# A change to a kernel

A Trainium2 kernel in raw Bass. Each change is traced through the code before it is run; then its result is given, and at the end why.

## The inputs

From the reference program:

~~~python
kernel_name = 'mk_conv_attn_hybrid_d4_conv_nchw512_r4_bdd4ac'
~~~

The reference program's inputs, by name, type and shape:

~~~text
x: float32 [2, 128, 16, 16]
L0_conv_wq: float32 [16, 128]
L0_conv_bq: float32 [16]
L0_conv_wk: float32 [16, 128]
L0_conv_bk: float32 [16]
L0_conv_wv: float32 [128, 128]
L0_conv_bv: float32 [128]
L0_conv_gamma_pos: float32 [1]
L0_conv_gamma_chan: float32 [1]
L0_conv_alpha: float32 [1]
L0_conv_beta: float32 [1]
L1_conv_weight: float32 [128, 128, 3, 3]
L1_conv_bias: float32 [128]
L1_conv_mask_weight: float32 [128]
L1_conv_filter: float32 [128, 1]
L2_attn_W_Q: float32 [128, 128]
L2_attn_b_Q: float32 [128]
L2_attn_W_K: float32 [128, 128]
L2_attn_b_K: float32 [128]
L2_attn_W_V: float32 [128, 128]
L2_attn_b_V: float32 [128]
L2_attn_W_O: float32 [128, 128]
L2_attn_b_O: float32 [128]
L2_ffn_Wr: float32 [8, 128]
L2_ffn_br: float32 [8]
L2_ffn_W1: float32 [8, 128, 256]
L2_ffn_b1: float32 [8, 256]
L2_ffn_W2: float32 [8, 256, 128]
L2_ffn_b2: float32 [8, 128]
L3_attn_l_in_w: float32 [384, 128]
L3_attn_l_in_b: float32 [384]
L3_attn_l_out_w: float32 [128, 128]
L3_attn_l_out_b: float32 [128]
L3_attn_g_in_w: float32 [384, 128]
L3_attn_g_in_b: float32 [384]
L3_attn_g_out_w: float32 [128, 128]
L3_attn_g_out_b: float32 [128]
L3_attn_ffn_w1: float32 [512, 128]
L3_attn_ffn_b1: float32 [512]
L3_attn_ffn_w2: float32 [128, 512]
L3_attn_ffn_b2: float32 [128]
L3_attn_ln1_g: float32 [128]
L3_attn_ln1_b: float32 [128]
L3_attn_ln2_g: float32 [128]
L3_attn_ln2_b: float32 [128]
L3_ffn_gate_w: float32 [128, 16]
L3_ffn_routing_bias: float32 [16]
L3_ffn_w1: float32 [16, 128, 1365]
L3_ffn_w2: float32 [16, 128, 1365]
L3_ffn_w3: float32 [16, 1365, 128]
L3_ffn_sw1: float32 [128, 1365]
L3_ffn_sw2: float32 [128, 1365]
L3_ffn_sw3: float32 [1365, 128]
~~~

## The kernel

This version passes the check below. Parts that the changes do not touch are left out, as marked.

~~~python
from contextlib import ExitStack
import concourse.bass as bass
from concourse import mybir
F32 = mybir.dt.float32
BF16 = mybir.dt.bfloat16
F32R = mybir.dt.float32r
ALU = mybir.AluOpType
ACT = mybir.ActivationFunctionType
AX = mybir.AxisListType
C = 128
B = 2
SIDE = 16
PIX = SIDE * SIDE
N = B * PIX
NT = N // 128
C8 = C // 8
GROUP = 4
HEADS, HD = 8, 16
# ... lines 19 to 31 left out
WINDOW = 5
# ... lines 33 to 41 left out
L3_COLS = [("g_in", 3 * C), ("l_in", 3 * C), ("g_out", 2 * C), ("l_out", 2 * C), ("ffn1", FF), ("ffn2", FT * C),
           ("g_bq", 2), ("l_bq", 2), ("g_bk", 1), ("l_bk", 1), ("ffn_b1", FT), ("gate", E3)]
ROWS = [("bv", C), ("bV", C), ("bO", C), ("br", E2), ("g_bv", C), ("l_bv", C), ("g_out_b", C), ("l_out_b", C), ("ffn_b2", C), ("ln1_g", C), ("ln1_b", C),
# ... lines 45 to 55 left out
LN_ATT2, LN_FFN2, LN_ATT3, LN_MID3, LN_END3, LN_FFN3 = range(6)
# ... lines 57 to 60 left out
WARM_NORM = {LN_ATT2: 10, LN_FFN2: 18, LN_ATT3: 12, LN_MID3: 16, LN_FFN3: 30}
WARM_COPY = 1
def turn_of(k):
    return k - (k > LN_END3)
WINDOWS = [(0, 0, 128 - WINDOW), (128 - 2 * WINDOW, 128 - WINDOW, 128 + WINDOW), (128, 128 + WINDOW, PIX)]
EDGE_Q, EDGE_K = 2 * WINDOW, 4 * WINDOW
EDGE = EDGE_Q * HEADS
ROWS4 = 4
UNITS = []
for _b in range(B):
    UNITS += [("g", _b, 0), ("g", _b, 1), ("e", _b, 1), ("l", _b, 0), ("l", _b, 2)]
# ... lines 72 to 88 stand in the diff
def build(nc, x_in, conv_w, taps_w, att_w, experts2_w, b2_w, l3_w, rows_w, sw1_in, sw2_in, sw3_in, w1_in, w2_in, w3_in, out):
    with ExitStack() as ctx:
        sems = {}
        def sem(name):
            if name not in sems:
                sems[name] = ctx.enter_context(nc.semaphore(name))
            return sems[name]
        def sb(name, shape, dt=F32):
            return ctx.enter_context(nc.sbuf_tensor(name, shape, dt))
        ROOM = 13312
# ... lines 99 to 113 left out
        bank = [ctx.enter_context(nc.psum_tensor(f"bank{i}", [128, 512], F32)) for i in range(8)]
# ... lines 115 to 126 left out
        def c3(name):
            a, n = L3_AT[name]
            return l3[:, a:a + n]
        def row(name, mid=None):
            a, n = ROW_AT[name]
            r = rows[:, a:a + n]
            return r if mid is None else r.unsqueeze(1).broadcast_to([128, mid, n])
        ident = sb("ident", [128, 128])
        ident_bf = sb("ident_bf", [128, 128], BF16)
        band = sb("band", [128, 128], BF16)
        edge_band = sb("edge_band", [128, EDGE_K], BF16)
# ... lines 138 to 140 left out
        head_mask = sb("head_mask", [128, HEADS])
        pair_mask = sb("pair_mask", [128, 2])
        den_row = sb("den_row", [128, 4])
        ramp = sb("ramp", [128, SIDE])
        before = sb("before", [128, E3, E3])
# ... lines 146 to 187 left out
        u3 = sb("u3", [128, NT, C])
# ... lines 189 to 197 left out
        nothing = sb("nothing", [1, 1])
# ... lines 199 to 230 left out
        q3 = [[room("keys", [128, N]) for half in range(2)] for s in "gl"]
# ... lines 232 to 237 left out
        p3T = room("keys", [128, TURN_SLOTS, 512])
        o3 = sb("o3", [128, 2, 512])
        rd3 = sb("rd3", [128, 16])
        rd3_wide = sb("rd3_wide", [128, 4, 4, 32])
        ob3 = sb("ob3", [128, B, 2, 2, PIX])
# ... lines 243 to 254 left out
        count = sb("count", [128, E3])
# ... lines 256 to 274 left out
        spread = sb("spread", [128, 2, N], F32R)
# ... lines 276 to 281 left out
        def _(sp):
# ... lines 283 to 305 left out
            def load_chunk(p, k, always=False):
# ... lines 307 to 317 left out
                with sp.If(other < 1):
                    sp.sem_inc(sem(f"w1_in{p}"), 16)
                    sp.sem_inc(sem(f"w2_in{p}"), 16)
                    sp.sem_inc(sem(f"w3_in{p}"), 32)
# ... lines 322 to 333 left out
        def _(pool):
# ... lines 335 to 397 left out
        def _(pe):
# ... lines 399 to 404 left out
            pe.sem_inc(sem("expert2_mm"), CREDIT)
            pe.sem_inc(sem("down_mm"), 1)
            pe.sem_inc(sem("scatter_mm"), 1)
            pe.sem_inc(sem("spread_mm"), 1)
# ... lines 409 to 480 left out
            def ln_transpose(k, b, spare):
                keep_warm(spare, WARM_NORM[k])
                for t in range(NT):
                    pe.wait_ge(sem("y_ready"), NT * turn_of(k) + t + 1)
                    tr(bank[b + t // 2][:, 128 * (t % 2):128 * (t % 2) + 128], y[k][:, t, :], ident[:]).then_inc(sem("yT_mm"), 1)
# ... lines 486 to 504 left out
            for t in range(NT):
                pe.wait_ge(sem("kqb_ready"), t // 2 + 1)
                last = mm(bank[1][:, 128 * t:128 * t + 128], kqb[:, t // 2, :], ident[:], start=False,
# ... lines 508 to 510 left out
            for b in range(B):
                pe.wait_ge(sem("ek_ready"), b + 1)
                for t in range(2):
                    last = tr(bank[3][:, (2 * b + t) * 128:(2 * b + t) * 128 + 128], ek[:, b, 128 * t:128 * t + 128],
                              ident[:])
# ... lines 516 to 525 left out
            for t in range(NT):
                last = tr(bank[3][:, 128 * t:128 * t + 128], eq[:, t, :], ident[:])
# ... lines 528 to 530 left out
            for t in range(NT):
                last = mm(bank[4][:, HEADS * t:HEADS * t + HEADS], eqT[:, 128 * t:128 * t + 128], ksum[:, t // 2, :],
# ... lines 533 to 539 left out
            for t in range(NT):
                last = mm(bank[7][:, 128 * t:128 * t + 128],
                          rden2[:, t, :, :].rearrange("p h c -> p (h c)"), ident[:],
# ... lines 543 to 559 left out
            def hidden2(i, p):
# ... lines 561 to 563 left out
                for half in range(2):
                    mm(bank[4 + 2 * (p % 2) + half][:, :], ew2[p][:, C * half:C * half + C], yt[:],
                       start=True, stop=True).then_inc(sem("hidden2_mm"), 1)
            def output2(i, p):
                e = STEPS2 * i + p
                pe.wait_ge(sem("y2_added"), e + 1)
                for half in range(2):
                    pe.wait_ge(sem("h2_ready"), 2 * CREDIT + 2 * e + half + 1)
                    for t in range(NT):
                        last = mm(bank[2 + p % 2][:, 128 * t:128 * t + 128],
                                  h2[:, 2 * (p % 2) + half, 128 * t:128 * t + 128],
                                  ew2[p][:, 2 * C + C * half:3 * C + C * half],
                                  start=(half == 0 and t == 0), stop=(half == 1 and t == NT - 1),
# ... lines 577 to 585 left out
            for t in range(NT):
                last = tr(bank[0][0:E2, 128 * t:128 * t + 128], comb2[:, t, :], ident[:])
# ... lines 588 to 594 left out
            ln_transpose(LN_ATT3, 2, spare=0)
            pe.wait_ge(sem("l3_in"), 16)
            yt = yT[LN_ATT3]
            def queries_keys(s):
                w = c3(("g_in", "l_in")[s])
                images_product(bank[5 + 2 * s], w[:, C:2 * C], LN_ATT3).then_inc(sem("k3_mm"), 1)
                mm(bank[4 + 2 * s][:, :], w[:, 0:C], yt[:], start=True, stop=True).then_inc(sem("q3_mm"), 1)
            def global_values():
                pe.wait_ge(sem("k3_ready"), 1)
                for t in range(NT):
                    last = mm(bank[5][:, 128 * t:128 * t + 128], yt[:, 128 * t:128 * t + 128], c3("g_in")[:, 2 * C:3 * C],
# ... lines 606 to 612 stand in the diff
                        last = mm(bank[6 + b][:, 128 * w:128 * w + 128], yt[:, b * PIX + start:b * PIX + start + 128],
                                  c3("l_in")[:, 2 * C:3 * C], start=True, stop=True)
                last.then_inc(sem("vl_mm"), 1)
            def scores(u):
                kind, b, t = UNITS[u]
                if u:
                    pe.wait_ge(sem("exp3"), PART_AT[u])
                if kind == "e":
                    start = b * PIX + WINDOWS[t][0]
                    pe.wait_ge(sem("q_edge_ready"), 1)
                    mm(bank[0][0:EDGE, 0:EDGE_K], q_edge[:, b, :, :].rearrange("p q h -> p (q h)"),
                       k3[1][:, start:start + EDGE_K], start=True, stop=False)
                    mm(bank[0][0:EDGE, 0:EDGE_K], ident_bf[:, 0:EDGE], edge_band[:], start=False, stop=True)\
                        .then_inc(sem("score3_mm"), 1)
                    return
                s = "gl".index(kind)
                n = PIX if kind == "g" else 128
                queries = b * PIX + (128 * t if kind == "g" else WINDOWS[t][0])
                keys = b * PIX + (0 if kind == "g" else WINDOWS[t][0])
                if kind == "l":
                    for r in range(ROWS4):
                        mm(bank[r][:, 0:2 * n], ident_bf[:], band[:].unsqueeze(1).broadcast_to([128, 2, n]),
# ... lines 635 to 656 stand in the diff
                    return
                for i in range(4):
                    r, part = (g, i) if kind == "g" else (2 * g + i // 2, i % 2)
                    last = tr(to[:, 128 * i:128 * i + 128], p3[:, u % 2, r, 128 * part:128 * part + 128], ident[:])
                last.then_inc(sem("p3T_mm"), 1)
# ... lines 662 to 675 stand in the diff
                                  vl[0:EDGE_K, b * len(WINDOWS) + t, h, :], turned[:, :, h],
                                  start=True, stop=True, tile_position=(0, r))
                elif kind == "g":
# ... lines 679 to 721 stand in the diff
                if s == 1:
                    last.then_inc(sem("att3_mm"), 1)
            queries_keys(0)
            queries_keys(1)
            pe.wait_ge(sem("masks_made"), 1)
            pe.wait_ge(sem("k3_ready"), 1)
            scores(0)
            global_values()
# ... lines 730 to 754 stand in the diff
            keep_warm(2, 1)
            spread_quotients(3)
            keep_warm(2, WARM_DIVIDE)
            project(1, 1)
            ln_transpose(LN_MID3, 5, spare=0)
            for f in range(FT):
                images_product(bank[1 + f], c3("ffn1")[:, 128 * f:128 * f + 128], LN_MID3).then_inc(sem("ff3_mm"), 1)
            for b in range(B):
                for f in range(FT):
                    pe.wait_ge(sem("hf3_ready"), f + 1)
                    for t in range(2):
                        token = b * PIX + 128 * t
                        last = mm(bank[0 if b else 6][:, 128 * t:128 * t + 128], hf3[:, f, token:token + 128],
                                  c3("ffn2")[:, C * f:C * f + C], start=(f == 0 and t == 0),
# ... lines 769 to 772 left out
            for t in range(NT):
                wait_turned(LN_FFN3, t // 2)
                last = mm(bank[4][:, E3 * t:E3 * t + E3], yt[:, 128 * t:128 * t + 128], c3("gate"), start=True, stop=True)
# ... lines 776 to 793 left out
            def places():
                pe.wait_ge(sem("chosen_ready"), 1)
                flat = chosen_bf[:].rearrange("p t e -> p (t e)")
                mm(bank[6][:, 0:NT * E3], earlier_bf[:], flat, start=True, stop=False, skip_group_check=True)
# ... lines 798 to 805 left out
            def gather(p, k, first=False):
# ... lines 807 to 810 left out
                for t in range(NT):
                    for part in range(3):
                        mm(bank[4][:, 0:SLOTS], y_bf[:, t, part, :], pick_bf[:, p, t, :],
                           start=(t == 0 and part == 0), stop=(t == NT - 1 and part == 2))
# ... lines 815 to 824 left out
            def scatter(p):
                mm(bank[7][:, :], ye_hi[:, p, :], spread[:, p, :], start=False, stop=False, skip_group_check=True)
                return mm(bank[7][:, :], ye_lo[:, p, :], spread[:, p, :], start=False, stop=False, skip_group_check=True)
            for t in range(HT):
                shared_up(t)
                if t == 1:
                    for q in range(NT):
                        mm(bank[7][:, 128 * q:128 * q + 128], t5[:, q, :], ident[:], start=(q == 0), stop=False,
# ... lines 833 to 840 left out
            def compute(p, k, uses):
# ... lines 842 to 844 left out
                for g, (t0, t1) in enumerate(GROUPS):
                    slot = (3 * (1 - p) + g) % 2
                    pe.wait_ge(sem("he_ready"), 3 * k + g + 1)
                    for w, b, name in ((w1, slot, "a3_mm"), (w2, 2 + slot, "b3_mm")):
# ... lines 849 to 858 left out
                for t in range(HT):
                    for g, (t0, _) in enumerate(GROUPS):
# ... lines 861 to 878 left out
        def _(act):
            act.sem_inc(sem("h2_ready"), 2 * CREDIT)
            act.sem_inc(sem("spread_ready"), 1)
            def copy(dst, src):
                return nc.scalar.activation(dst, src, ACT.Copy)
# ... lines 884 to 887 left out
            copy(x0T[:].rearrange("p t c -> p (t c)"), bank[3][:, :]).then_inc(sem("x0T_ready"), 1)
            for b in range(B):
                act.wait_ge(sem("nmax0_ready"), b + 1)
                for t in range(2):
                    nc.scalar.activation(p0[:, b, t, :], bank[4 + b][:, PIX * t:PIX * t + PIX], ACT.Exp,
# ... lines 893 to 895 left out
            for b in range(B):
                nc.scalar.activation(pc[:, b, :], bank[6][:, C * b:C * b + C], ACT.Exp, bias=minc[:, b:b + 1], scale=-1.0,
                                     accum_out=sumc[:, b:b + 1]).then_inc(sem("expc"), 1)
            for b in range(B):
                act.wait_ge(sem("p0T_mm"), b + 1)
                copy(p0T[:, b, :, :].rearrange("p t n -> p (t n)"), bank[b][:, :]).then_inc(sem("p0T_ready"), 1)
# ... lines 902 to 905 left out
            def prepare(func):
                nc.scalar.activation(nothing[:], ones[0:1, 0:1], func).then_inc(sem("act_prepared"), 1)
                prepared[0] += 1
                act.wait_ge(sem("act_prepared"), prepared[0])
            prepared = [0]
            def deviation(k):
                prepare(ACT.Sqrt)
                act.wait_ge(sem("lmv_ready"), k + 1)
                nc.scalar.activation(lsd[:, k, :], lmv[:, k, :, 1], ACT.Sqrt, bias=eps[:]).then_inc(sem("lsd_ready"), 1)
            def ln_copy(k, b):
                for half in range(2):
                    act.wait_ge(sem("yT_mm"), NT * turn_of(k) + 2 * half + 2)
                    copy(yT[k][:, PIX * half:PIX * half + PIX], bank[b + half][:, 0:PIX])\
# ... lines 919 to 921 left out
            for b in range(B):
                last = copy(t2[:, 2 * b:2 * b + 2, :].rearrange("p t c -> p (t c)"), bank[7 if b else 3][:, 0:PIX])
            last.then_inc(sem("t2_ready"), 1)
            prepare(ACT.Exp)
            for b in range(B):
                act.wait_ge(sem("knmax_ready"), 1)
                nc.scalar.activation(ek[:, b, :], bank[0][:, PIX * b:PIX * b + PIX], ACT.Exp, bias=knmax[:, b:b + 1],
                                     accum_out=sek[:, b:b + 1]).then_inc(sem("ek_ready"), 1)
            act.wait_ge(sem("ekT_mm"), 1)
            copy(ekT[:].rearrange("p t c -> p (t c)"), bank[3][:, :]).then_inc(sem("ekT_ready"), 1)
            act.wait_ge(sem("qs_ready"), 1)
            nc.scalar.activation(eq[:].rearrange("p t c -> p (t c)"), qs[:].rearrange("p g c -> p (g c)"), ACT.Exp)\
                .then_inc(sem("eq_ready"), 1)
            act.wait_ge(sem("eqT_mm"), 1)
            copy(eqT[:], bank[3][:, :]).then_inc(sem("eqT_ready"), 1)
            act.wait_ge(sem("num2_mm"), 1)
            copy(num2[:], bank[6][:, :]).then_inc(sem("num2_ready"), 1)
# ... lines 939 to 941 left out
            nc.scalar.activation(e2[:], lg2[:], ACT.Exp).then_inc(sem("e2_ready"), 1)
            prepare(ACT.Gelu)
            with act.Fori(0, E2 // STEPS2) as i:
                for p in range(STEPS2):
                    e = STEPS2 * i + p
                    act.wait_ge(sem(f"ew2_in{p}"), 16 * i + 16)
                    act.wait_ge(sem("expert2_mm"), e + 1)
                    for half in range(2):
                        h = 2 * (p % 2) + half
                        act.wait_ge(sem("hidden2_mm"), 2 * e + half + 1)
                        nc.scalar.activation(h2[:, h, :], bank[4 + h][:, :], ACT.Gelu,
                                             bias=ew2[p][:, 4 * C + half:4 * C + half + 1]).then_inc(sem("h2_ready"), 1)
# ... lines 954 to 974 stand in the diff
                                         bias=nmax3[0:EDGE, u, 0:1]).then_inc(sem("exp3"), 1)
                    return
                m = PIX if kind == "g" else 128
                for r in range(ROWS4):
                    act.wait_ge(sem("nmax3_ready"), PART_AT[u] + r + 1)
                    for half in range(2):
                        last = nc.scalar.activation(p3[:, u % 2, r, m * half:m * half + m],
                                                    bank[r][:, m * half:m * half + m], ACT.Exp,
# ... lines 983 to 1004 stand in the diff
            for f in range(FT):
                act.wait_ge(sem("ff3_mm"), f + 1)
                nc.scalar.activation(hf3[:, f, :], bank[1 + f][:, :], ACT.Relu, bias=c3("ffn_b1")[:, f:f + 1])\
                    .then_inc(sem("hf3_ready"), 1)
            deviation(LN_END3)
            deviation(LN_FFN3)
            ln_copy(LN_FFN3, 5)
            act.wait_ge(sem("lg3_ready"), 1)
            nc.scalar.activation(e3[:], lg3[:], ACT.Exp).then_inc(sem("e3_ready"), 1)
# ... lines 1014 to 1018 left out
            def copy_turned_choice(p, k):
                act.wait_ge(sem("scatter_mm"), k + 1)
                act.wait_ge(sem("spread_mm"), k + 2)
                copy(spread[:, p, :], bank[6][:, :]).then_inc(sem("spread_ready"), 1)
            def activate(p, k):
                for g, (t0, t1) in enumerate(GROUPS):
                    slot = (3 * (1 - p) + g) % 2
# ... lines 1026 to 1028 left out
                    nc.scalar.activation(silu[:, slot, 0:n], bank[slot][:, 0:n], ACT.Silu)\
# ... lines 1030 to 1045 left out
        def _(dve):
            tt = nc.vector.tensor_tensor
            ts = nc.vector.tensor_scalar
            stt = nc.vector.scalar_tensor_tensor
            done = [0]
            def note(ins):
                done[0] += 1
                ins.then_inc(sem("dve_step"), 1)
            def settle(ins=None):
                if ins is not None:
                    note(ins)
                dve.wait_ge(sem("dve_step"), done[0])
            def flat(x):
                return x.rearrange("p a b -> p (a b)")
            dve.sem_inc(sem("y2_added"), CREDIT)
            dve.sem_inc(sem("he_ready"), CREDIT)
            dve.sem_inc(sem("ye_ready"), 1)
            dve.wait_ge(sem("conv_in"), 16)
            dve.wait_ge(sem("rows_in"), 16)
            note(tt(mix[:, 0:1], cc("alpha"), cc("gamma_pos"), ALU.mult))
            note(tt(mix[:, 1:2], cc("beta"), cc("gamma_chan"), ALU.mult))
            note(stt(mix[:, 2:3], cc("alpha"), 1.0, cc("beta"), ALU.add, ALU.add))
            settle(stt(mask_w[:], cc("filter"), 1.0, cc("mask_weight"), ALU.is_equal, ALU.mult))
            note(ts(mask_w[:], mask_w[:], -2.0 / (SIDE - 1), None, ALU.mult))
            dve.wait_ge(sem("k0_mm"), 1)
            ts(k0[:], bank[1][0:C8, :], cc("bk")[0:C8, :], None, ALU.add).then_inc(sem("k0_ready"), 1)
            dve.wait_ge(sem("v0_mm"), 1)
            tt(v0T[:], bank[2][:, :].rearrange("p (t c) -> p t c", t=NT), row("bv", NT), ALU.add)\
# ... lines 1074 to 1081 left out
            for b in range(B):
                dve.wait_ge(sem("exp0"), 2 * b + 2)
                settle(nc.vector.reciprocal(sum0[:, b, :], sum0[:, b, :]))
                settle(ts(sum0[:, b, :], sum0[:, b, :], mix[:, 0:1], None, ALU.mult))
                for t in range(2):
                    ts(p0[:, b, t, :], p0[:, b, t, :], sum0[:, b, t:t + 1], None, ALU.mult).then_inc(sem("p0_ready"), 2)
            dve.wait_ge(sem("expc"), B)
            settle(nc.vector.reciprocal(sumc[:], sumc[:]))
            settle(ts(sumc[:], sumc[:], mix[:, 1:2], None, ALU.mult))
            for b in range(B):
                ts(pc[:, b, :], pc[:, b, :], sumc[:, b:b + 1], None, ALU.mult).then_inc(sem("pc_ready"), 1)
            dve.wait_ge(sem("pcT_mm"), 1)
            nc.vector.tensor_copy(flat(pcT[:]), bank[2][:, 0:B * C]).then_inc(sem("pcT_ready"), 1)
            for b in range(B):
# ... lines 1096 to 1098 left out
                note(nc.vector.bn_aggr(gmv[:, b, :], gst[:, b, :]))
            settle()
            dve.sem_inc(sem("gmv_ready"), 1)
            dve.wait_ge(sem("group_made"), 1)
            for b in range(B):
                grid = x1[:, b, :].rearrange("p (h w) -> p h w", h=SIDE)
                note(nc.vector.tensor_reduce(sums[:, 0, b, :], grid, AX.X, ALU.add))
                note(nc.vector.tensor_reduce(sums[:, 1, b, :], grid.rearrange("p h w -> p w h"), AX.X, ALU.add))
            dve.wait_ge(sem("gmean_mm"), 1)
            note(tt(gdev[:], gmv[:, :, 0], bank[0][:, 0:B], ALU.subtract))
# ... lines 1109 to 1111 left out
            note(nc.vector.tensor_reduce(total[:], sums[:, 0, :, :], AX.X, ALU.add))
# ... lines 1113 to 1115 left out
            ts(gvar[:], bank[1][:, 0:B], EPS, None, ALU.add).then_inc(sem("gvar_ready"), 1)
# ... lines 1117 to 1146 left out
            for b in range(B):
# ... lines 1148 to 1150 left out
                ts(pad[:, b, 1:1 + SIDE, 1:1 + SIDE], mask[:, b, :, :], 0.0, None, ALU.max).then_inc(sem("pad_ready"), 1)
# ... lines 1152 to 1157 left out
            def measure(k, src, tiles, gain=None):
# ... lines 1159 to 1163 left out
                if tiles[-1] == NT - 1:
                    last.then_inc(sem("lmv_ready"), 1)
                    dve.wait_ge(sem("lmv_ready"), k + 1)
                    note(ts(lve[:, k, :], lmv[:, k, :, 1], EPS, None, ALU.add))
                else:
                    settle(last)
                if gain is not None:
                    for t in tiles:
                        note(stt(z3[:, t, :], src(t), lmv[:, k, t, 0:1], gain, ALU.subtract, ALU.mult))
            def normalise(k, src, gain=None, shift=None, out=None, measured=0):
# ... lines 1174 to 1177 left out
                for t in range(NT):
                    if gain is None:
                        ins = ts(y[k][:, t, :], src(t), lmv[:, k, t, 0:1], lr[:, k, t:t + 1], ALU.subtract, ALU.mult)
# ... lines 1181 to 1185 left out
                    else:
                        note(ins)
# ... lines 1188 to 1200 left out
            ts(knmax[:], kmax[:], -1.0, None, ALU.mult).then_inc(sem("knmax_ready"), 1)
            settle(ts(kq[:], kmax[:], ca("bK"), ca("bQ"), ALU.add, ALU.add))
            dve.wait_ge(sem("ident_made"), 1)
            for b in range(B):
                ts(kqb[:, b, :], ones[:], kq[:, b:b + 1], None, ALU.mult).then_inc(sem("kqb_ready"), 1)
            dve.wait_ge(sem("v2_mm"), 1)
            tt(v2[:], bank[2][:, :].rearrange("p (t c) -> p t c", t=NT), row("bV", NT), ALU.add).then_inc(sem("v2_ready"), 1)
            dve.wait_ge(sem("q2_mm"), 1)
            settle(nc.vector.tensor_reduce(qmax[:], bank[1][:, :].rearrange("p (g c) -> p g c", c=HD), AX.X, ALU.max))
            tt(qs[:], bank[1][:, :].rearrange("p (g c) -> p g c", c=HD),
               qmax[:].unsqueeze(2).broadcast_to([128, NT * HEADS, HD]), ALU.subtract).then_inc(sem("qs_ready"), 1)
            dve.wait_ge(sem("masks_made"), 1)
            nc.vector.tensor_reduce(pair_mask[:], head_mask[:].rearrange("p (r l) -> p l r", l=2), AX.X, ALU.add)\
                .then_inc(sem("pairs_made"), 1)
            dve.wait_ge(sem("ek_ready"), B)
            for b in range(B):
                last = ts(ksum[:, b, :], head_mask[:], sek[:, b:b + 1], None, ALU.mult)
# ... lines 1218 to 1222 left out
            note(tt(t2[:], t2[:], row("bO", NT), ALU.add))
            dve.wait_ge(sem("den2_mm"), 1)
            settle(nc.vector.reciprocal(rd2[:], bank[4][:, 0:NT * HEADS]))
            nc.vector.tensor_copy(rden2[:].rearrange("p t h c -> p (t h) c"),
                                  rd2[:].unsqueeze(2).broadcast_to([128, NT * HEADS, HD])).then_inc(sem("rden2_ready"), 1)
            dve.wait_ge(sem("spread2_mm"), 1)
            dve.wait_ge(sem("num2_ready"), 1)
            for b in range(B):
                part = slice(PIX * b, PIX * b + PIX)
                tt(heads2[:, part], bank[7][:, part], num2[:, part], ALU.mult).then_inc(sem("heads2_ready"), 1)
            dve.wait_ge(sem("att2_mm"), 1)
            settle(tt(flat(t3[:]), bank[0][:, :], flat(t2[:]), ALU.add))
            normalise(LN_FFN2, tiles_of(t3))
            def logits(lg, b, n, bias, m):
                settle(tt(lg[:], bank[b][:, 0:NT * n].rearrange("p (t e) -> p t e", e=n), row(bias, NT), ALU.add))
# ... lines 1238 to 1241 left out
            def compare(x, cmp, n):
                other = x[:].unsqueeze(2).broadcast_to([128, NT, n, n])
                own = x[:].unsqueeze(3).broadcast_to([128, NT, n, n])
                note(tt(tiles(cmp[:, 0, :, :], n), other, own, ALU.is_gt))
                settle(tt(tiles(cmp[:, 1, :, :], n), other, own, ALU.is_equal))
# ... lines 1247 to 1256 left out
            settle(nc.vector.reciprocal(s2[:], s2[:]))
# ... lines 1258 to 1264 left out
            with dve.Fori(0, E2 // STEPS2) as i:
                for p in range(STEPS2):
                    e = STEPS2 * i + p
                    dve.wait_ge(sem("expert2_mm"), CREDIT + e + 1)
                    dve.wait_ge(sem("t4_added"), e + 1)
                    for t in range(NT):
                        last = stt(t4[:, t, :], bank[2 + p % 2][:, 128 * t:128 * t + 128],
                                   comb2[:, t, bass.ds(e, 1)], t4[:, t, :], ALU.mult, ALU.add)
                    last.then_inc(sem("t4_added"), 1)
                    dve.wait_ge(sem("t4_added"), e + 2)
                    dve.sem_inc(sem("y2_added"), 1)
            dve.wait_ge(sem("bias2_mm"), 1)
# ... lines 1277 to 1290 stand in the diff
                return tt(dst, src.rearrange("p (t h c) -> p t h c", t=n, h=HEADS),
                          bias.unsqueeze(1).broadcast_to([128, n, HEADS, HD]), ALU.add)
            def global_values():
# ... lines 1294 to 1300 stand in the diff
                        at = b * PIX + edge
                        last = tt(q_edge[:, b, :, :].rearrange("p q (r l) -> p q r l", l=2)[:, :, :, half],
                                  q3[1][half][:, at:at + EDGE_Q].unsqueeze(2).broadcast_to([128, EDGE_Q, HEADS // 2]),
                                  head_mask[:].rearrange("p (r l) -> p r l", l=2)[:, :, half].unsqueeze(1)
                                  .broadcast_to([128, EDGE_Q, HEADS // 2]), ALU.mult)
                last.then_inc(sem("q_edge_ready"), 1)
            def local_values():
                nw = len(WINDOWS)
                dve.wait_ge(sem("vl_mm"), 1)
# ... lines 1310 to 1312 left out
            def largest(u):
                kind = UNITS[u][0]
                dve.wait_ge(sem("score3_mm"), u + 1)
                if kind == "e":
                    nc.vector.tensor_reduce(nmax3[0:EDGE, u, 0:1], bank[0][0:EDGE, 0:EDGE_K], AX.X, ALU.max,
                                            negate=True).then_inc(sem("nmax3_ready"), 1)
                    return
                m = PIX if kind == "g" else 128
                for r in range(ROWS4):
                    nc.vector.tensor_reduce(nmax3[:, u, 2 * r:2 * r + 2],
# ... lines 1323 to 1368 stand in the diff
            add_attention(1)
            normalise(LN_MID3, tiles_of(u3), gain=row("ln1_g"), shift=lambda t: row("ln1_b"), measured=NT // B)
            dve.wait_ge(sem("y_ready"), NT * turn_of(LN_MID3) + NT)
            settle(tt(u3[:], y[LN_MID3][:], row("ffn_b2", NT), ALU.add))
            note(tt(t4[:], t4[:], row("ln2_b", NT), ALU.add))
            for b in range(B):
                own = u3[:, 2 * b:2 * b + 2, :]
                dve.wait_ge(sem("ffn3_mm"), b + 1)
                settle(tt(flat(own), bank[0 if b else 6][:, 0:PIX], flat(own), ALU.add))
                if b == 0:
                    measure(LN_END3, tiles_of(u3), range(NT // B), gain=row("ln2_g"))
            normalise(LN_END3, tiles_of(u3), gain=row("ln2_g"), shift=lambda t: t4[:, t, :], out=t5, measured=NT // B)
# ... lines 1381 to 1390 left out
            def weigh():
# ... lines 1392 to 1394 left out
                settle(nc.vector.reciprocal(s3[:], s3[:]))
# ... lines 1396 to 1399 left out
                note(tt(weight_bf[:, :, :, 2], left[:], weight_bf[:, :, :, 1], ALU.subtract))
            def find_places():
# ... lines 1402 to 1404 left out
                note(ts(place[:], place[:], -1.0, None, ALU.add))
                settle(nc.vector.tensor_copy(count[:], bank[6][:, E3 * NT:E3 * NT + E3]))
                settle(ts(chunks[:], count[:], 0.0, None, ALU.is_gt))
                for n in range(1, BLOCKS):
                    settle(stt(chunks[:], count[:], float(n * SLOTS), chunks[:], ALU.is_gt, ALU.add))
                settle(tt(cmp3[:, 0, 0:E3, :], before[:], chunks[:].unsqueeze(1).broadcast_to([128, E3, E3]), ALU.mult))
                settle(nc.vector.tensor_reduce(first[:], cmp3[:, 0, 0:E3, :], AX.X, ALU.add))
            def order_chunks():
                settle(tt(pairs[:, 0:1], first[:, E3 - 1:E3], chunks[:, E3 - 1:E3], ALU.add))
                settle(ts(pairs[:, 1:2], pairs[:, 0:1], 0.5, -0.25, ALU.mult, ALU.add))
                settle(ts(pairs[:, 2:3], pairs[:, 1:2], ROUND, ROUND, ALU.add, ALU.subtract))
                settle(stt(pairs[:, 3:4], pairs[:, 2:3], -2.0, pairs[:, 0:1], ALU.mult, ALU.add))
                note(nc.vector.tensor_copy(pairs_int[:], pairs[0:1, 2:4]))
                by_pair = plan[:, 4, :].rearrange("p (i l) -> p i l", l=2)
                settle(stt(by_pair, chunk_odd[:], pairs[:, 2:3], chunk_half[:], ALU.mult, ALU.add))
                settle(ts(pairs[:, 4:5], pairs[:, 2:3], 2.0, None, ALU.mult))
                settle(ts(plan[:, 0, :], chunk_no[:], pairs[:, 4:5], None, ALU.is_ge))
# ... lines 1422 to 1424 left out
            def plan_experts():
# ... lines 1426 to 1428 left out
                note(ts(plan[:, 0, :], plan[:, 0, :], -1.0, None, ALU.add))
            def plan_blocks():
                settle(tt(reach[:], reach[:], first[:].unsqueeze(1).broadcast_to([128, NK, E3]), ALU.mult))
                settle(nc.vector.tensor_reduce(plan[:, 3, :], reach[:], AX.X, ALU.max))
                note(tt(plan[:, 2, 2:NK], plan[:, 0, 2:NK], plan[:, 0, 0:NK - 2], ALU.not_equal))
                settle(tt(plan[:, 1, :], plan[:, 4, :], plan[:, 3, :], ALU.subtract))
                settle(ts(plan[:, 1, :], plan[:, 1, :], float(BLOCKS), float(SLOTS), ALU.min, ALU.mult))
                settle(nc.vector.tensor_copy(plan_int[:], plan[0:1, 0:3, :]))
                dve.sem_inc(sem("plan_ready"), 1)
            def choose(p, k):
                e = dve.value_load(plan_int[0:1, 0, bass.ds(k, 1)], min_val=0, max_val=E3 - 1)
                at = dve.value_load(plan_int[0:1, 1, bass.ds(k, 1)], min_val=0, max_val=BLOCKS * SLOTS)
                for t in range(NT):
                    last = ts(pick_bf[:, p, t, :], slot_no[:, bass.ds(at, SLOTS)], place[:, t, bass.ds(e, 1)], None,
# ... lines 1443 to 1450 left out
            def multiply(p, k):
                dve.wait_ge(sem("down_mm"), k + 1)
                for g, (t0, t1) in enumerate(GROUPS):
                    slot = (3 * (1 - p) + g) % 2
# ... lines 1455 to 1457 left out
                    tt(he[:, p, t0:t1, :].rearrange("p t s -> p (t s)"), bank[2 + slot][:, 0:n], silu[:, slot, 0:n],
# ... lines 1459 to 1466 left out
            for part in (spread, ye_hi, ye_lo):
                note(ts(part[:, 0, :], slot_no[:, 0:part.shape[2]], 0.0, None, ALU.mult))
            note(nc.vector.memset(plan[:, 2, 0:2], 0.0))
# ... lines 1470 to 1474 left out
            settle(ts(chosen[:], rank3[:], float(K3), None, ALU.is_lt))
# ... lines 1476 to 1499 left out
            nc.vector.tensor_copy(flat(outT[:]), bank[7][:, :]).then_inc(sem("out_ready"), 1)
# ... lines 1501 to 1505 left out
        for name, (first, count) in at.items():
# ... lines 1507 to 1532 left out
        for half in range(2):
# ... lines 1534 to 1571 left out
~~~

## The check

Each version is built for the chip and then run in the instruction-level simulator with its race detector on. The run must end, and the outputs must be finite and agree with the reference within bounds. A version can fail by a data race, a semaphore race, a deadlock, NaN or inf, wrong values, a read of memory that it has not written, or a refusal by the build. The simulator fills memory that was never written with NaN and refuses most reads of bytes that still belong to an earlier tile.

## Change 1, to the kernel above

~~~diff
--- before.py
+++ after.py
@@ -72,17 +72,36 @@
 UNITS_B = len(UNITS) // B
 PARTS = {"g": 4, "e": 1, "l": 4}
 TURNS = {"g": 4, "e": 1, "l": 2}
-BY_ACT = {"g": (3,), "e": (), "l": (1,)}
 ATTENDS = {"g": 2, "e": 1, "l": 2}
+AHEAD = {"g": 3, "e": 1, "l": 1}
 def total_before(table):
     out = [0]
     for kind, _, _ in UNITS:
         out.append(out[-1] + table[kind])
     return out
-PART_AT, TURN_AT, ATTEND_AT = total_before(PARTS), total_before(TURNS), total_before(ATTENDS)
-TURN_LIST = [(u, g) for u, (kind, _, _) in enumerate(UNITS) for g in range(TURNS[kind])]
-TURN_BY_ACT = [g in BY_ACT[UNITS[u][0]] for u, g in TURN_LIST]
-TURN_COUNT = [TURN_BY_ACT[:n + 1].count(TURN_BY_ACT[n]) for n in range(len(TURN_LIST))]
+PART_AT, ATTEND_AT = total_before(PARTS), total_before(ATTENDS)
+DENOMINATORS_AFTER = {UNITS_B - 1: 0, UNITS_B: 1, 2 * UNITS_B - 2: 2}
+SPREAD_AFTER = {UNITS_B: 0, UNITS_B + 1: 1}
+PROJECT_AFTER = UNITS_B + 2
+COPY_OUT_AFTER = {UNITS_B - 2: 0, UNITS_B: 1, 2 * UNITS_B - 2: 2}
+TURNED = []
+for _u, (_kind, _, _) in enumerate(UNITS):
+    TURNED += [("turn", _u, _g) for _g in range(AHEAD[_kind])]
+    if _u == len(UNITS) - 1:
+        TURNED.append(("spread", 2))
+    TURNED += [("turn", _u, _g) for _g in range(AHEAD[_kind], TURNS[_kind])]
+    if _u in SPREAD_AFTER:
+        TURNED.append(("spread", SPREAD_AFTER[_u]))
+    if _u in DENOMINATORS_AFTER:
+        TURNED.append(("denominators", DENOMINATORS_AFTER[_u]))
+    if _u == PROJECT_AFTER:
+        TURNED.append(("project", 0))
+BY_ACT = [_n for _n, _e in enumerate(TURNED) if _e[0] == "turn" and UNITS[_e[1]][0] == "g" and _e[2] == 2]
+TURN_AT = {_e: _n for _n, _e in enumerate(TURNED)}
+def taken(n):
+    return sum((m in BY_ACT) == (n in BY_ACT) for m in range(n + 1))
+TURN_ORDER = [_e for _e in TURNED if _e[0] == "turn"]
+TURN_SLOT = {_e: _n for _n, _e in enumerate(TURN_ORDER)}
 TURN_SLOTS = 4
 def attend_of(u, g):
     return ATTEND_AT[u] + (g // 2 if UNITS[u][0] == "g" else g) + 1
@@ -606,7 +625,7 @@
                               start=True, stop=True)
                 last.then_inc(sem("vg_mm"), 1)
             def local_values():
-                pe.wait_ge(sem("q3_ready"), 4)
+                pe.wait_ge(sem("q3_ready"), 3)
                 pe.wait_ge(sem("k3_ready"), 2)
                 for b in range(B):
                     for w, (start, _, _) in enumerate(WINDOWS):
@@ -635,22 +654,24 @@
                            start=True, stop=False, skip_group_check=True)
                 for half in range(2):
                     if u == 0:
-                        pe.wait_ge(sem("q3_ready"), half + 1)
+                        pe.wait_ge(sem("q3_odd" if half else "q3_ready"), 1)
                     for r in range(ROWS4):
                         rows4 = slice(32 * r, 32 * r + 32)
                         last = mm(bank[r][:, n * half:n * half + n], q3[s][half][rows4, queries:queries + 128],
                                   k3[s][rows4, keys:keys + n], start=(kind == "g"), stop=True,
                                   tile_position=(32 * r, 0), skip_group_check=True)
                 last.then_inc(sem("score3_mm"), 1)
-            def wait_copied(n):
-                pe.wait_ge(sem("p3T_act" if TURN_BY_ACT[n] else "p3T_dve"), TURN_COUNT[n])
+            def wait_taken(n):
+                pe.wait_ge(sem("taken_act" if n in BY_ACT else "taken_dve"), taken(n))
+            def room_to_turn(*what):
+                n = TURN_AT[what]
+                if n >= 2:
+                    wait_taken(n - 2)
+                return bank[6 + n % 2]
             def turn(u, g):
                 kind = UNITS[u][0]
-                n = TURN_AT[u] + g
+                to = room_to_turn("turn", u, g)
                 pe.wait_ge(sem("exp3"), PART_AT[u] + (g + 1 if kind != "l" else 2 * g + 2))
-                if n >= 2:
-                    wait_copied(n - 2)
-                to = bank[6 + n % 2]
                 if kind == "e":
                     tr(to[0:EDGE_K, 0:EDGE], p3[0:EDGE, u % 2, 0, 0:EDGE_K], ident[0:EDGE, 0:EDGE])\
                         .then_inc(sem("p3T_mm"), 1)
@@ -662,14 +683,14 @@
             def attend(u, a):
                 kind, b, t = UNITS[u]
                 for g in ((2 * a, 2 * a + 1) if kind == "g" else (a,)):
-                    wait_copied(TURN_AT[u] + g)
+                    wait_taken(TURN_AT["turn", u, g])
                 if b and kind == "g" and t == 0 and a == 0:
-                    pe.wait_ge(sem("ob3_ready"), 1)
+                    pe.wait_ge(sem("o3_copied"), 1)
                 if b and kind == "e":
-                    pe.wait_ge(sem("u3_added"), 1)
+                    pe.wait_ge(sem("o3_copied"), 2)
                 if kind == "e":
                     _, first, end = WINDOWS[t]
-                    turned = p3T[0:EDGE_K, TURN_AT[u] % TURN_SLOTS, 0:EDGE].rearrange("p (q h) -> p q h", h=HEADS)
+                    turned = p3T[0:EDGE_K, TURN_SLOT["turn", u, 0] % TURN_SLOTS, 0:EDGE].rearrange("p (q h) -> p q h", h=HEADS)
                     for h in range(HEADS):
                         r = 32 * (h % 4)
                         last = mm(bank[5][r:r + 32, h // 4 * PIX + first:h // 4 * PIX + end],
@@ -679,43 +700,40 @@
                     for j in range(2):
                         for i in range(4):
                             r, h = 32 * i, 4 * a + i
-                            slot = (TURN_AT[u] + h // 2) % TURN_SLOTS
+                            slot = TURN_SLOT["turn", u, h // 2] % TURN_SLOTS
                             n = 2 * (h % 2) + j
                             last = mm(bank[4][r:r + 32, a * PIX + 128 * t:a * PIX + 128 * t + 128],
                                       vg[:, 2 * b + j, h, :], p3T[:, slot, 128 * n:128 * n + 128],
                                       start=(j == 0), stop=(j == 1), tile_position=(0, r))
                 else:
                     start, first, end = WINDOWS[t]
-                    slot = (TURN_AT[u] + a) % TURN_SLOTS
+                    slot = TURN_SLOT["turn", u, a] % TURN_SLOTS
                     for i in range(4):
                         r, h = 32 * i, 4 * a + i
                         last = mm(bank[5][r:r + 32, a * PIX + first:a * PIX + end], vl[:, b * len(WINDOWS) + t, h, :],
                                   p3T[:, slot, 128 * i + first - start:128 * i + end - start],
                                   start=True, stop=True, tile_position=(0, r))
                 last.then_inc(sem("attend3"), 1)
-            def den_bank(n):
-                return bank[0] if n == 3 else bank[4 + n % 2]
             def denominators(n):
                 pe.wait_ge(sem("o3_copied"), n + 1)
-                if n:
-                    pe.wait_ge(sem("ob3_ready"), n)
+                to = bank[0] if n == 3 else room_to_turn("denominators", n)
                 for q in range(4):
-                    last = mm(den_bank(n)[:, 4 * q:4 * q + 4], o3[:, n % 2, 128 * q:128 * q + 128], den_row[:],
+                    last = mm(to[:, 4 * q:4 * q + 4], o3[:, n % 2, 128 * q:128 * q + 128], den_row[:],
                               start=True, stop=True)
                 last.then_inc(sem("den3_mm"), 1)
             def spread_quotients(n):
                 pe.wait_ge(sem("rd3_ready"), n + 1)
+                to = bank[0] if n == 3 else room_to_turn("spread", n)
                 for q in range(4):
-                    last = mm(den_bank(n)[:, 128 * q:128 * q + 128],
-                              rd3_wide[:, q, :, :].rearrange("p j c -> p (j c)"), ident[:],
+                    last = mm(to[:, 128 * q:128 * q + 128], rd3_wide[:, q, :, :].rearrange("p j c -> p (j c)"), ident[:],
                               start=True, stop=True)
                 last.then_inc(sem("spread3_mm"), 1)
             def project(b, s):
                 pe.wait_ge(sem("ob3_ready"), 2 * b + s + 1)
+                to = bank[1] if b else bank[6 + TURN_AT["project", 0] % 2]
                 for t in range(2):
                     for half in range(2):
-                        last = mm(bank[1 if b else 5][:, 128 * t:128 * t + 128],
-                                  ob3[:, b, s, half, 128 * t:128 * t + 128],
+                        last = mm(to[:, 128 * t:128 * t + 128], ob3[:, b, s, half, 128 * t:128 * t + 128],
                                   c3(("g_out", "l_out")[s])[:, C * half:C * half + C],
                                   start=(s == 0 and t == 0 and half == 0), stop=(s == 1 and t == 1 and half == 1),
                                   skip_group_check=True)
@@ -730,25 +748,26 @@
             local_values()
             pe.wait_ge(sem("v3_ready"), 2)
             for u, (kind, b, _) in enumerate(UNITS):
-                ahead = 3 if kind == "g" else 1
-                for g in range(min(ahead, TURNS[kind])):
+                for g in range(AHEAD[kind]):
                     turn(u, g)
                 if u + 1 < len(UNITS):
                     scores(u + 1)
-                if u in (3, 5, 8):
-                    denominators((3, 5, 8).index(u))
-                if u == 6:
+                else:
+                    spread_quotients(2)
+                if kind == "g":
+                    attend(u, 0)
+                for g in range(AHEAD[kind], TURNS[kind]):
+                    turn(u, g)
+                for a in range(1 if kind == "g" else 0, ATTENDS[kind]):
+                    attend(u, a)
+                if u in SPREAD_AFTER:
+                    spread_quotients(SPREAD_AFTER[u])
+                if u in DENOMINATORS_AFTER:
+                    denominators(DENOMINATORS_AFTER[u])
+                if u == PROJECT_AFTER:
+                    room_to_turn("project", 0)
                     project(0, 0)
                     project(0, 1)
-                attend_first = kind == "g"
-                if attend_first:
-                    attend(u, 0)
-                for g in range(ahead, TURNS[kind]):
-                    turn(u, g)
-                for a in range(1 if attend_first else 0, ATTENDS[kind]):
-                    attend(u, a)
-                if u in (3, 5, 8):
-                    spread_quotients((3, 5, 8).index(u))
             keep_warm(2, WARM_DIVIDE)
             denominators(3)
             project(1, 0)
@@ -954,21 +973,21 @@
             act.wait_ge(sem("comb2T_mm"), 1)
             copy(comb2T[:], bank[0][0:E2, :]).then_inc(sem("comb2T_ready"), 1)
             deviation(LN_ATT3)
+            prepare(ACT.Exp)
             ln_copy(LN_ATT3, 2)
             def queries(s):
                 act.wait_ge(sem("q3_mm"), s + 1)
-                for half in range(2):
+                for half in range(1 if s == 0 else 2):
                     nc.scalar.activation(q3[s][half][:], bank[4 + 2 * s][:, :], ACT.Identity,
                                          bias=c3("gl"[s] + "_bq")[:, half:half + 1], scale=pair_mask[:, half:half + 1])\
                         .then_inc(sem("q3_ready"), 1)
-            prepare(ACT.Exp)
             act.wait_ge(sem("pairs_made"), 1)
             queries(0)
             queries(1)
             def exps(u):
                 kind = UNITS[u][0]
                 if u >= 2:
-                    act.wait_ge(sem("p3T_mm"), TURN_AT[u - 1])
+                    act.wait_ge(sem("p3T_mm"), TURN_SLOT["turn", u - 2, TURNS[UNITS[u - 2][0]] - 1] + 1)
                 if kind == "e":
                     act.wait_ge(sem("nmax3_ready"), PART_AT[u] + 1)
                     nc.scalar.activation(p3[0:EDGE, u % 2, 0, 0:EDGE_K], bank[0][0:EDGE, 0:EDGE_K], ACT.Exp,
@@ -983,22 +1002,22 @@
                                                     bias=nmax3[:, u, 2 * r + half:2 * r + half + 1])
                     last.then_inc(sem("exp3"), 1)
             def copy_turned(u, g):
-                n = TURN_AT[u] + g
-                act.wait_ge(sem("p3T_mm"), n + 1)
-                if n >= TURN_SLOTS:
-                    act.wait_ge(sem("attend3"), attend_of(*TURN_LIST[n - TURN_SLOTS]))
-                copy(p3T[:, n % TURN_SLOTS, :], bank[6 + n % 2][:, :]).then_inc(sem("p3T_act"), 1)
+                n, slot = TURN_AT["turn", u, g], TURN_SLOT["turn", u, g]
+                act.wait_ge(sem("p3T_mm"), slot + 1)
+                if slot >= TURN_SLOTS:
+                    act.wait_ge(sem("attend3"), attend_of(*TURN_ORDER[slot - TURN_SLOTS][1:]))
+                copy(p3T[:, slot % TURN_SLOTS, :], bank[6 + n % 2][:, :]).then_inc(sem("taken_act"), 1)
             def copy_out(n):
                 act.wait_ge(sem("attend3"), ATTEND_AT[(2, UNITS_B, UNITS_B + 2, 2 * UNITS_B)[n]])
                 if n >= 2:
                     act.wait_ge(sem("ob3_ready"), n - 1)
                 copy(o3[:, n % 2, :], bank[4 + n % 2][:, :]).then_inc(sem("o3_copied"), 1)
             for u, (kind, _, _) in enumerate(UNITS):
-                if u in (2, UNITS_B, UNITS_B + 2):
-                    copy_out((2, UNITS_B, UNITS_B + 2).index(u))
                 exps(u)
-                for g in BY_ACT[kind]:
-                    copy_turned(u, g)
+                if kind == "g":
+                    copy_turned(u, 2)
+                if u in COPY_OUT_AFTER:
+                    copy_out(COPY_OUT_AFTER[u])
             copy_out(3)
             deviation(LN_MID3)
             ln_copy(LN_MID3, 5)
@@ -1277,14 +1296,14 @@
             settle(tt(flat(t4[:]), bank[1][:, :], flat(t4[:]), ALU.add))
             normalise(LN_ATT3, tiles_of(t4))
             dve.wait_ge(sem("y_ready"), NT * turn_of(LN_ATT3) + NT)
-            settle(tt(u3[:], y[LN_ATT3][:], row("g_out_b", NT), ALU.add))
-            note(tt(u3[:], u3[:], row("l_out_b", NT), ALU.add))
             dve.wait_ge(sem("l3_in"), 16)
             def keys(s):
                 dve.wait_ge(sem("k3_mm"), s + 1)
                 ts(k3[s][:], bank[5 + 2 * s][:, :], c3("gl"[s] + "_bk"), HD ** -0.5, ALU.add, ALU.mult)\
                     .then_inc(sem("k3_ready"), 1)
             keys(0)
+            dve.wait_ge(sem("q3_ready"), 1)
+            ts(q3[0][1][:], bank[4][:, :], pair_mask[:, 1:2], c3("g_bq")[:, 1:2], ALU.mult, ALU.add).then_inc(sem("q3_odd"), 1)
             keys(1)
             def values(dst, src, side, n):
                 bias = row(side + "_bv").rearrange("p (h c) -> p h c", h=HEADS)
@@ -1294,7 +1313,7 @@
                 dve.wait_ge(sem("vg_mm"), 1)
                 values(vg[:, :, :, 0:HD], bank[5][:, :], "g", NT).then_inc(sem("v3_ready"), 1)
             def edge_queries():
-                dve.wait_ge(sem("q3_ready"), 4)
+                dve.wait_ge(sem("q3_ready"), 3)
                 edge = WINDOWS[1][1]
                 for half in range(2):
                     for b in range(B):
@@ -1323,46 +1342,61 @@
                                             bank[r][:, 0:2 * m].rearrange("p (h n) -> p h n", h=2),
                                             AX.X, ALU.max, negate=True).then_inc(sem("nmax3_ready"), 1)
             def copy_turned(u, g):
-                n = TURN_AT[u] + g
-                dve.wait_ge(sem("p3T_mm"), n + 1)
-                if n >= TURN_SLOTS:
-                    dve.wait_ge(sem("attend3"), attend_of(*TURN_LIST[n - TURN_SLOTS]))
+                n, slot = TURN_AT["turn", u, g], TURN_SLOT["turn", u, g]
+                dve.wait_ge(sem("p3T_mm"), slot + 1)
+                if slot >= TURN_SLOTS:
+                    dve.wait_ge(sem("attend3"), attend_of(*TURN_ORDER[slot - TURN_SLOTS][1:]))
                 part, size = (slice(0, EDGE_K), EDGE) if UNITS[u][0] == "e" else (slice(0, 128), 512)
-                nc.vector.tensor_copy(p3T[part, n % TURN_SLOTS, 0:size], bank[6 + n % 2][part, 0:size])\
-                    .then_inc(sem("p3T_dve"), 1)
-            def den_bank(n):
-                return bank[0] if n == 3 else bank[4 + n % 2]
+                nc.vector.tensor_copy(p3T[part, slot % TURN_SLOTS, 0:size], bank[6 + n % 2][part, 0:size])\
+                    .then_inc(sem("taken_dve"), 1)
             def invert(n):
                 dve.wait_ge(sem("den3_mm"), n + 1)
                 if n:
                     dve.wait_ge(sem("spread3_mm"), n)
-                settle(nc.vector.reciprocal(rd3[:], den_bank(n)[:, 0:16]))
+                found = bank[0] if n == 3 else bank[6 + TURN_AT["denominators", n] % 2]
+                settle(nc.vector.reciprocal(rd3[:], found[:, 0:16]))
+                if n < 3:
+                    dve.sem_inc(sem("taken_dve"), 1)
                 nc.vector.tensor_copy(rd3_wide[:].rearrange("p q j c -> p (q j) c"),
                                       rd3[:].unsqueeze(2).broadcast_to([128, 16, 32])).then_inc(sem("rd3_ready"), 1)
             def divide(n):
                 dve.wait_ge(sem("spread3_mm"), n + 1)
-                tt(ob3[:, n // 2, n % 2, :, :].rearrange("p h q -> p (h q)"), den_bank(n)[:, :], o3[:, n % 2, :], ALU.mult)\
+                found = bank[0] if n == 3 else bank[6 + TURN_AT["spread", n] % 2]
+                tt(ob3[:, n // 2, n % 2, :, :].rearrange("p h q -> p (h q)"), found[:, :], o3[:, n % 2, :], ALU.mult)\
                     .then_inc(sem("ob3_ready"), 1)
+                if n < 3:
+                    dve.wait_ge(sem("ob3_ready"), n + 1)
+                    dve.sem_inc(sem("taken_dve"), 1)
             def add_attention(b):
                 own = u3[:, 2 * b:2 * b + 2, :]
                 dve.wait_ge(sem("att3_mm"), b + 1)
-                settle(tt(flat(own), bank[1 if b else 5][:, 0:PIX], flat(own), ALU.add))
+                found = bank[1] if b else bank[6 + TURN_AT["project", 0] % 2]
+                settle(tt(flat(own), found[:, 0:PIX], flat(own), ALU.add))
+            def turned_last(u):
+                return TURNS[UNITS[u][0]] - 1
             for u, (kind, _, _) in enumerate(UNITS):
                 largest(u)
                 if u == 0:
                     global_values()
                     local_values()
                     edge_queries()
-                if u in (4, 6, 9):
-                    divide((4, 6, 9).index(u))
-                for g in range(TURNS[kind]):
-                    if g not in BY_ACT[kind]:
+                elif UNITS[u - 1][0] != "e":
+                    copy_turned(u - 1, turned_last(u - 1))
+                if u - 1 in SPREAD_AFTER:
+                    divide(SPREAD_AFTER[u - 1])
+                if u - 1 in DENOMINATORS_AFTER:
+                    invert(DENOMINATORS_AFTER[u - 1])
+                if u - 1 == PROJECT_AFTER:
+                    add_attention(0)
+                    dve.sem_inc(sem("taken_dve"), 1)
+                for g in range(AHEAD[kind]):
+                    if kind != "g" or g < 2:
                         copy_turned(u, g)
-                if u in (3, 5, 8):
-                    invert((3, 5, 8).index(u))
-                if u == 6:
-                    add_attention(0)
-                    dve.sem_inc(sem("u3_added"), 1)
+                if u == 0:
+                    settle(tt(u3[:], y[LN_ATT3][:], row("g_out_b", NT), ALU.add))
+                    note(tt(u3[:], u3[:], row("l_out_b", NT), ALU.add))
+            divide(2)
+            copy_turned(len(UNITS) - 1, turned_last(len(UNITS) - 1))
             measure(LN_MID3, tiles_of(u3), range(NT // B), gain=row("ln1_g"))
             invert(3)
             divide(3)
~~~

### Trace

1. The diff in order.
   - Tables: `BY_ACT`, `TURN_AT`, `TURN_LIST` and `TURN_COUNT` give way to `TURNED`, `TURN_SLOT`, `taken(n)` and the `*_AFTER` maps.
   - PE `local_values`: `q3_ready` 4 becomes 3. `scores(0)` waits on `q3_odd` for half 1.
   - PE: `room_to_turn` puts turns, denominators 0-2, spreads 0-2 and `project(0, ·)` on banks 6 and 7. `attend` waits on `o3_copied`.
   - PE loop: reordered.
   - ACT: `prepare(ACT.Exp)` moves up, `queries(0)` does one half, and `exps`, `copy_turned` and `copy_out` are re-indexed and moved.
   - DVE: writes `q3[0][1]`, moves the `u3` setup, increments `taken_dve` by copy or by `sem_inc`, and has a new loop order.

2. Table by hand. Units 0-9 are g g e l l g g e l l. `TURNED`:
   - u0 is n0-3, u1 is n4-7, u2 is n8, u3 is n9-10, u4 is n11-12, denominators 0 is n13.
   - u5 is n14-17, spread 0 is n18, denominators 1 is n19.
   - u6 is n20-23, spread 1 is n24, u7 is n25, project is n26.
   - u8 is n27-28, denominators 2 is n29, turn(9,0) is n30, spread 2 is n31, turn(9,1) is n32.
   - `BY_ACT` is 2, 6, 16, 22.

   The PE loop issues in that order: u4 ends with denominators 0, u5 with spread 0 then denominators 1, u9 has spread 2 between its turns. The orders agree.

3. Does DVE increment `taken_dve` in index order? Its loop gives:
   - u0: n0, n1. u1: n3, n4, n5. u2: n7, n8. u3: n9. u4: n10, n11.
   - u5: n12, invert(0)=n13, n14, n15.
   - u6: n17, divide(0)=n18, invert(1)=n19, n20, n21.
   - u7: n23, divide(1)=n24, n25. u8: n26, n27. u9: n28, n29, n30. Tail: n31, n32.

   This is ascending without the ACT entries, so `taken(n)` counts exactly. ACT gives 2, 6, 16, 22 in order.

4. Can a sequencer increment run ahead of the work it stands for? `invert` has `settle(nc.vector.reciprocal(...))` before `dve.sem_inc(sem("taken_dve"), 1)`. `divide` waits `ob3_ready` n+1 first, and `add_attention` ends in `settle`. The Trainium skill's PSUM page gives the Vector queue as strict FIFO, so earlier copies' increments precede. No other engine raises this semaphore, so the increments are not mixed.

5. Bank reuse on 6 and 7. `wait_taken(n - 2)` guards each.
   - n18 (bank 6) waits ACT's n16.
   - n24 waits ACT's n22.
   - n26 waits divide(1).
   - n28 waits n26, the `add_attention(0)` read.
   - n31 (bank 7) waits invert(2) of n29.

   `project(0, 0)` and `(0, 1)` share bank 6 as one group with one start. n0 and n1 follow `v3_ready` 2, after the value reads. The readers' formulas `6 + TURN_AT[...] % 2` match. No unordered pair in one bank is found.

6. Banks 4 and 5. `copy_out(0)` reads bank 4 once `attend3` is 4, and attend(5,0) waits `o3_copied` 1. `copy_out(1)` reads bank 5 at `attend3` 9, and u7 waits `o3_copied` 2. `copy_out(2)` waits 13, after which bank 4 is not written by an attend. Denominators no longer use these banks.

7. Deadlock, first trips.
   - u0: turns n0-n2; n2 needs DVE count 1. `scores(1)` needs `exp3` 4, which ACT finishes before its n2 copy. turn(0,3) needs n1. DVE copies n3 after `largest(1)`, and `scores(1)` is already issued.
   - u1: n4 waits ACT's n2. The slot 4 copy needs `attend3` 1, which is attend(0,0), issued earlier. n7 is copied after `largest(2)`, with slot 7 needing `attend3` 2.

8. Middle trip, u5.
   - n14 needs n12, copied by DVE after `largest(5)`; `scores(5)` came in u4. n15 needs invert(0), whose denominators 0 needs `copy_out(0)`, placed after `exps(3)`.
   - ACT's n16 has slot number 15 and needs `attend_of(4,0)` = 8, already issued.
   - n17 has slot number 16 and needs 9.
   - DVE copies n17 before divide(0), so attend(5,1) can finish and spread 0 follows.
   - denominators 1 needs `copy_out(1)`, which ACT reaches after n16 and which needs only `attend3` 9. n20 waits divide(0), and `exps(6)` comes after `copy_out(1)`. No cycle.

9. Last trips.
   - u8: n28 waits n26, and denominators 2 needs `copy_out(2)`, needing `attend3` 13 and `ob3_ready` 1, both past.
   - u9: n30 needs n28; n31 needs `rd3_ready` 3 and n29; n32 needs n30.
   - DVE then runs divide(2) and n32.
   - denominators 3 on bank 0 follows `o3_copied` 4, with all exps seen by turn(9,1). It ends.

10. Buffers. `p3` has two slots; `exps(u)` waits the last turn slot of u-2, for example 4 for u=2 and 13 for u=6. `o3` reuse waits `ob3_ready` n-1. `rd3_wide` is rewritten after `spread3_mm` n. `p3T` slots follow `TURN_SLOT` on writer and reader alike.

11. Is the new `q3[0][1]` write sound? `ts(q3[0][1][:], bank[4][:, :], pair_mask[:, 1:2], c3("g_bq")[:, 1:2], ALU.mult, ALU.add)` computes scale times x plus bias, as ACT did. DVE waits `q3_ready` 1, after ACT's read of bank 4, and ACT had waited `pairs_made`, so the mask write is ordered too. `l3_in` is waited. It has one PSUM tensor input and two pointer scalars, which the Trainium skill's Vector page permits when their dtypes agree; the declaration of `l3` is left out. PE waits `q3_odd` 1 before half 1 and before any attend overwrites bank 4.

12. `q3_ready` now totals 3: one from `queries(0)`, two from `queries(1)`. The waits of 3 in PE `local_values` and DVE `edge_queries` cover both local halves and the bank 6 reads.

13. Does the later `u3` setup still see its inputs? DVE waited all of `y_ready` for `LN_ATT3`, and the next `y` write printed is the later `normalise(LN_MID3`. The first sum is settled; the second is noted and invert(0)'s settle covers it before `add_attention(0)`. Where `y` lives is in left-out lines.

14. After the loop, `ln_transpose(LN_MID3, 5, ...)` writes banks 5 and 6 behind `y_ready`, which DVE raises after n32's copy and after divide(3), itself behind `copy_out(3)`. Semaphore names swap three for three, and no table shrinks below use.

15. Forecast: no fault is met. The riskiest access is the sharing of banks 6 and 7 by turns and quotient work; `wait_taken(n - 2)`, with the matching DVE order of step 3, closes it. What remains open is only left-out allocation. A pass is expected.

Verdict before the run: it passes the check (chance of passing: 88 in 100).

### Result

The version passed the check. It also gave the right result on a Trainium2 chip.

## Why change 1 passed

A near version failed with a data race:

~~~text
PsumBankConflict: PSUM bank conflict (core 0): Activation READ(bank4) and the earlier DVE READ(bank4) both use PSUM bank 4, partitions 0-31, and nothing orders them: the earlier instruction is DVE instruction #185 and engine Activation is only synchronized with DVE instructions through #183.
[cut]
~~~

From that version to this one:

~~~diff
--- before.py
+++ after.py
@@ -1303,5 +1303,5 @@
                     .then_inc(sem("k3_ready"), 1)
             keys(0)
-            dve.wait_ge(sem("q3_mm"), 1)
+            dve.wait_ge(sem("q3_ready"), 1)
             ts(q3[0][1][:], bank[4][:, :], pair_mask[:, 1:2], c3("g_bq")[:, 1:2], ALU.mult, ALU.add).then_inc(sem("q3_odd"), 1)
             keys(1)
~~~

The place most easily broken is PSUM bank 4 while the global queries are taken out. ACT's `queries(0)` reads `bank[4 + 2 * s]`, which is bank 4, for the even half. The change moves the odd half to DVE, which reads the same bank in `ts(q3[0][1][:], bank[4][:, :], ...)`. `q3_mm` at 1 says only that the matmul has finished, so it releases both readers together.

In this version DVE first meets `dve.wait_ge(sem("q3_ready"), 1)`. Only ACT's activations raise `q3_ready`, and the first is the bank 4 read, so its completion precedes DVE's read.

The near version waited on `q3_mm` instead. Its message names an Activation read and an earlier DVE read of bank 4 that "nothing orders". The one changed wait puts the read in `queries(0)` ahead of this `ts`, and with it the race is gone, so these two are the pair. ACT's later bank 4 read in `copy_out(0)` is ordered behind `ts` through `q3_odd`, PE's attends and `attend3`.

The deciding rule stands in the message and on the Trainium skill's PSUM page: two engines may not access one bank and quadrant at once, two reads included. What the near version does on a chip is not run.

The trace in hindsight. The forecast was right. Step 11 decided it: it placed DVE's new read behind `q3_ready` 1, "after ACT's read of bank 4", which is the ordering the near version lacked. Recounted against the code: the 33 entries of `TURNED`, the DVE order of step 3, slots 15 and 16 with attend counts 8 and 9, and `copy_out` thresholds 4, 9 and 13. 

Step 15 called the sharing of banks 6 and 7 the riskiest access; the near version's run points to bank 4, already closed in step 11. Steps 11 and 13 left the declaration of `l3` and the place of `y` to left-out lines. The pass settles both for the checker, and the right chip result agrees.

To carry over. When part of a PSUM evacuation moves to a second engine, check that the second reader waits on the first reader's completion and not merely on the matmul's semaphore, since two reads of one bank and quadrant also collide.
